# A change to a kernel

A Trainium2 kernel in raw Bass. Each change is traced through the code before it is run; then its result is given, and at the end why.

## The inputs

From the reference program:

~~~python
kernel_name = 'mk_vit_tower_cls_d4_tok_img1024_r4_8cb123'
~~~

The reference program's inputs, by name, type and shape:

~~~text
x: float32 [32, 3, 64, 64]
cls_tok: float32 [1, 1, 256]
L0_tok_W: float32 [256, 768]
L0_tok_b: float32 [256]
L0_tok_pos_emb: float32 [16, 256]
L0_attn_W_q: float32 [256, 256]
L0_attn_W_k: float32 [256, 256]
L0_attn_W_v: float32 [256, 256]
L0_ffn_Wr: float32 [8, 256]
L0_ffn_Wqkv: float32 [8, 256, 384]
L0_ffn_Wo: float32 [8, 128, 256]
L1_attn_W_in: float32 [1024, 256]
L1_attn_conv_w: float32 [512, 1, 4]
L1_attn_conv_b: float32 [512]
L1_attn_A_log: float32 [512, 16]
L1_attn_D: float32 [512]
L1_attn_W_out: float32 [256, 512]
L1_ffn_W1: float32 [8, 256, 1024]
L1_ffn_b1: float32 [8, 1024]
L1_ffn_W2: float32 [8, 1024, 256]
L1_ffn_b2: float32 [8, 256]
L1_ffn_Wr: float32 [256, 8]
L1_ffn_br: float32 [8]
L2_attn_w_down_q: float32 [128, 256]
L2_attn_w_down_kv: float32 [128, 256]
L2_attn_w_up_q: float32 [1024, 128]
L2_attn_w_up_k: float32 [1024, 128]
L2_attn_w_up_v: float32 [1024, 128]
L2_attn_w_out: float32 [256, 1024]
L2_attn_ln_scale: float32 [256]
L2_attn_ln_bias: float32 [256]
L2_ffn_gate_w: float32 [8, 256]
L2_ffn_w1: float32 [8, 256, 1408]
L2_ffn_w2: float32 [8, 1408, 256]
L2_ffn_w3: float32 [8, 256, 1408]
L3_attn_Wq: float32 [256, 256]
L3_attn_Wk: float32 [256, 128]
L3_attn_Wv: float32 [256, 128]
L3_attn_Wo: float32 [256, 256]
L3_attn_lambda_q1: float32 [8]
L3_attn_lambda_k1: float32 [8]
L3_attn_lambda_q2: float32 [8]
L3_attn_lambda_k2: float32 [8]
L3_attn_rms_w: float32 [16]
L3_ffn_W: float32 [32, 256, 256]
L3_ffn_b: float32 [32, 256]
L3_ffn_ids: int32 [8]
L3_ffn_weights: float32 [8]
~~~

## The kernel

This version passes the check below. Parts that the changes do not touch are left out, as marked.

~~~python
from contextlib import ExitStack
import numpy as np
import concourse.bass as bass
from concourse import mybir
F32 = mybir.dt.float32
I32 = mybir.dt.int32
F32R = mybir.dt.float32r
ALU = mybir.AluOpType
ACT = mybir.ActivationFunctionType
AX = mybir.AxisListType
BATCH = 32
SEQ = 17
D = 256
KD = D // 128
TOK = BATCH * SEQ
HALF = TOK // 2
GROUP = 7
TILES = -(-BATCH // GROUP)
ROWS = GROUP * SEQ
WIDTH = [min(GROUP, BATCH - GROUP * i) for i in range(TILES)]
N = [w * SEQ for w in WIDTH]
T0 = [ROWS * i for i in range(TILES)]
PK = 3 * 16 * 16 // 128
E0 = 8
HP = 128
QKVW = 3 * HP + 1
ROT = 32
INNER = 4
STATE = 16
STEPPED = 4
SCANNED = STATE - STEPPED
RINGS = 8
E1, F1C = 8, 8
E2, F2C = 4, 11
UNITS2 = 4 * TILES
# ... lines 36 to 38 left out
LOADED = 4
# ... lines 40 to 42 left out
ACC = 4
HI, LO = 0, 1
PARTS = ((HI, HI), (HI, LO), (LO, HI))
# ... lines 46 to 48 left out
QUADS = BATCH // 4
SLOT = 32
TINY = 2.0 ** -36
ADAPT = 8
LAMBDA_INIT = 0.8 - 0.6 * float(np.exp(-0.3 * 12))
MASKED = -1.0e30
def constants():
# ... lines 56 to 90 left out
    parts["sel"] = np.tile(heads.transpose(2, 1, 0).reshape(SLOT, 256), (4, 1)) * ((1.0 - LAMBDA_INIT) * TINY)
# ... lines 92 to 102 left out
def build(nc, dram, out, stop=99):
    CONST, const_np = constants()
    ctx = ExitStack()
    with ctx:
        sems = {}
        def sem(name):
            if name not in sems:
                sems[name] = ctx.enter_context(nc.semaphore(name))
            return sems[name]
        def sb(name, shape):
            return ctx.enter_context(nc.sbuf_tensor(name, [128] + shape, F32))
# ... lines 114 to 142 left out
        ids = ctx.enter_context(nc.sbuf_tensor("ids", [128, ADAPT], I32))
        PIECE = F2C * D
        HEAD, TAIL = 20912, 2 * PIECE
        assert RING1 * W1C <= 4 * PIECE and RING2 * W2C <= 4 * PIECE
        with nc.sbuf_tensor("ring", [128, 4 * PIECE], F32) as RING:
            with nc.sbuf_tensor("bc", [128, HEAD + TAIL], F32) as BC:
                pass
        RINGR = ctx.enter_context(nc.sbuf_tensor("ring_r", [128, 4 * PIECE], F32R))
        BCR = ctx.enter_context(nc.sbuf_tensor("bc_r", [128, HEAD + TAIL], F32R))
        PS = ctx.enter_context(nc.psum_tensor("PS", [128, 8, 512], F32))
        def const(name):
            a, w = CONST[name]
            return cst[:, a:a + w]
        def carve(region, start, sizes):
            got = []
            for dims in sizes:
                n = int(np.prod(dims))
                v = region[:, start:start + n]
                if len(dims) == 2:
                    v = v.rearrange("p (a b) -> p a b", a=dims[0])
                if len(dims) == 3:
                    v = v.rearrange("p (a b c) -> p a b c", a=dims[0], b=dims[1])
                got.append(v)
                start += n
            return got, start
        ident = const("ident")
# ... lines 169 to 173 left out
        LATE = misc[:, D:900]
# ... lines 175 to 187 left out
        STEP = STEPPED * BATCH
# ... lines 189 to 223 left out
        (q3, xTp, vz3, pd3, w_q3, w_q3r, w_k3, w_k3r, w_v3), end = carve(
            BC, A3, [(KD, BATCH * SLOT), (KD, BATCH * SLOT), (QUADS, 4 * 48), (2, H3 * SLOT), (KD, D), (KD, D),
                     (KD, D), (KD, D), (KD, 128)])
        assert end <= HEAD + TAIL, end
        zero3, _ = carve(BC, A3, [(2 * KD * BATCH * SLOT + QUADS * 192 + 2 * H3 * SLOT,)])
        (kx3, sm3, p3, pt3, ac3, sq3, aT3), end = carve(
            BC, 0, [(KD, 4, TOK), (3, TOK), (3, TOK), (2, H3 * SLOT), (4, HALF), (4, HALF), (KD, TOK)])
        (mx3, rs3, root3, rec3), end = carve(BC, end, [(3, 2 * H3), (3, 2 * H3), (HALF // 2,), (HALF // 2,)])
        assert end <= A3, end
        (rt3, k3), _ = carve(RING, 0, [(4, TOK), (KD, TOK)])
        (rsc, rtmp, rv2, rsel, rw, rt5), _ = carve(
            LATE, 0, [(TILES, 8), (TILES, 8), (TILES, 8), (2 * TILES, 8), (TILES, 8), (TILES, 12)])
        def bc(ap, dims):
            return ap.broadcast_to(dims)
        def four(ap, n):
            return ap.rearrange("p (a b) -> p a b", a=4)[:, :, 0:n]
        def half(a, s):
            return a[:, HALF * s:HALF * (s + 1)]
        def both(bank):
            return PS[:, bank:bank + 2, 0:HALF]
        def across(bank):
            return PS[:, bank:bank + 2, :].rearrange("p b n -> p (b n)")[:, 0:TOK]
        def halves(ap):
            return ap.rearrange("p (s t) -> p s t", s=2)
        def as_f32(ap):
            return ap.bitcast(F32)
        NORMS = ["n0", "n0f", "n1", "n1f", "n2", "n2b", "n2f", "n3", "n3f"]
        FED = [x for x in NORMS if x != "n2"]
        def nth(L, i=0):
            return TILES * NORMS.index(L) + i + 1
        def nth_T(L, i=0):
            return TILES * FED.index(L) + i + 1
        SUMS = ["f0", "m", "a3"]
        def nth_sum(L, i=0):
            return TILES * SUMS.index(L) + i + 1
        def down1_over(engine, q):
            if q % F1C == F1C - 1:
                engine.wait_ge(sem("f1_y"), TILES * (q // F1C + 1))
            else:
                engine.wait_ge(sem("f1_dn"), q + 1 - (q + 1) // F1C)
        def down2_over(engine, q):
            if q % F2C == F2C - 1:
                engine.wait_ge(sem("f2_y"), TILES * (q // F2C + 1))
            else:
                engine.wait_ge(sem("f2_dn"), q + 1 - (q + 1) // F2C)
# ... lines 269 to 272 left out
            def load(dst, name, s, src=None):
                loads[s] = loads.get(s, 0) + 16
                sp.dma_start(dst, dram[name] if src is None else src).then_inc(sem(s), 16)
# ... lines 276 to 341 left out
        def _(pe):
            def mm(dst, lhsT, rhs, start=True, stop=True):
                return nc.tensor.matmul(dst, lhsT, rhs, start=start, stop=stop)
            def norm_T(L):
                for i in range(TILES):
                    pe.wait_ge(sem("norm_xn"), nth(L, i))
                    if i >= 2:
                        pe.wait_ge(sem("norm_xT"), nth_T(L, i - 2))
                    src = yn if L == "n2b" else xn
                    for c in range(KD):
                        last = nc.tensor.transpose(PS[:, i % 2, 128 * c:128 * c + N[i]],
                                                   src[:N[i], i, 128 * c:128 * (c + 1)], ident[:N[i], :N[i]])
                    last.then_inc(sem("norm_tr"), 1)
                pe.wait_ge(sem("norm_xT"), nth_T(L, TILES - 1))
            pe.wait_ge(sem("ld_tok"), 48)
            pe.wait_ge(sem("ld_const"), 16)
            for i in range(TILES):
                o = PS[:N[i], i, 0:D]
                for c in range(PK):
                    mm(o, patch[:, c, T0[i]:T0[i] + N[i]], w_tok[:, c, :], c == 0, False)
                mm(o, const("spread")[0:2 * SEQ, 0:N[i]], pos[0:2 * SEQ, :], False, True).then_inc(sem("t_ps"), 1)
            if stop >= 1:
                norm_T("n0")
# ... lines 365 to 389 left out
                def probs_T(i):
                    pe.wait_ge(sem("a0_p"), i + 1)
                    nc.tensor.transpose(PS[:N[i], i, 128:128 + N[i]], p0[:N[i], i, 0:N[i]],
                                        ident[:N[i], :N[i]]).then_inc(sem("a0_t"), 1)
                def mix(i):
                    pe.wait_ge(sem("a0_pt"), i + 1)
                    mm(PS[:N[i], i, 256:512], pt0[:N[i], i, 0:N[i]], v0[:N[i], i, :]).then_inc(sem("a0_o"), 1)
# ... lines 397 to 401 left out
            if stop >= 2:
# ... lines 403 to 414 left out
                for i in range(TILES):
# ... lines 416 to 420 left out
                    for c in range(KD):
                        mm(PS[:, b, 112 * c:112 * c + w], xn[:N[i], i, 128 * c:128 * c + 128], G[:N[i], i, 0:w])
                    mm(PS[0:SEQ, b, 224:224 + w], const("place")[:N[i], :], G[:N[i], i, 0:w]).then_inc(sem("f0_g"), 1)
                pe.wait_ge(sem("f0_xg"), TILES)
                for gk in range(4):
# ... lines 426 to 491 left out
            def acc(i):
                return PS[:N[i], ACC + i // 2, D * (i % 2):D * (i % 2) + D]
# ... lines 494 to 501 left out
                def up1(C):
                    pe.wait_ge(sem("w_lo"), C + 1)
                    if C >= 2:
                        pe.wait_ge(sem("f1_f"), C - 1)
                    w = [v[:, C % RING1, 0:KD * 128].rearrange("p (k m) -> p k m", k=KD) for v in (hi1, lo1)]
                    for s in range(2):
                        for k in range(KD):
                            for a, b in PARTS:
                                last = mm(PS[:, 2 * (C % 2) + s, 0:HALF], w[a][:, k, :], half(xs1[:, KD * b + k, :], s),
                                          k == 0 and a == b, k == KD - 1 and a == LO)
                    last.then_inc(sem("f1_z"), 1)
# ... lines 513 to 552 left out
            if stop >= 5:
# ... lines 554 to 585 left out
                def scores2(u):
                    i, g = u // 4, u % 4
                    r = slice(T0[i], T0[i] + N[i])
                    if u >= 3:
                        pe.wait_ge(sem("u_sm"), u - 2)
                    pe.wait_ge(sem("a2_qm"), u + 1)
                    for m in range(4):
                        for eo in range(2):
                            last = mm(PS[:N[i], (0, 1, 6)[u % 3], ROWS * m:ROWS * m + N[i]],
                                      qm2[:, 8 * (u % 2) + 2 * m + eo, 0:N[i]], k2[:, 2 * m + eo, r], eo == 0, eo == 1)
                    last.then_inc(sem("u_s"), 1)
                def probs2(u):
                    i = u // 4
                    pe.wait_ge(sem("a2_pn"), u + 1)
                    if u >= 2:
                        pe.wait_ge(sem("u_pt"), u - 1)
                    for hh in range(4):
                        last = nc.tensor.transpose(PS[:N[i], 2 + u % 2, 128 * hh:128 * hh + N[i]],
                                                   p2[:N[i], u % 4, ROWS * hh:ROWS * hh + N[i]], ident[:N[i], :N[i]])
                    last.then_inc(sem("u_t"), 1)
                def mix2(u):
                    i, g = u // 4, u % 4
                    pe.wait_ge(sem("u_pt"), u + 1)
                    if u >= 2:
                        pe.wait_ge(sem("a2_ot"), u - 1)
                    for hh in range(4):
                        q = DH2 * (hh % 2)
                        last = mm(PS[q:q + DH2, 4 + u % 2, 128 * (hh // 2):128 * (hh // 2) + N[i]],
                                  v2[:N[i], i, DH2 * (4 * g + hh):DH2 * (4 * g + hh + 1)],
                                  pt2[:N[i], u % 2, ROWS * hh:ROWS * hh + N[i]])
                    last.then_inc(sem("a2_o"), 1)
                def project2(i):
                    pe.wait_ge(sem("a2_ot"), 4 * (i + 1))
                    if i >= 1:
                        pe.wait_ge(sem("a2_h"), i)
                    for c in range(8):
                        last = mm(PS[:N[i], 7, 0:D], oT2[:, 8 * (i % 2) + c, 0:N[i]], w_o2[:, c, :], c == 0, c == 7)
                    last.then_inc(sem("a2_out"), 1)
# ... lines 624 to 677 left out
            if stop >= 7:
                norm_T("n3")
                pe.wait_ge(sem("ld_a3"), 128)
                pe.wait_ge(sem("a3_zero"), 1)
                for i in range(QUADS):
                    for c in range(KD):
                        last = mm(PS[:, 6 + i // 4, 128 * (i % 4):128 * (i % 4) + 128],
                                  xTp[:, c, 128 * i:128 * i + 128], w_v3[:, c, :], c == 0, c == KD - 1)
                    if i % 4 == 3:
                        last.then_inc(sem("a3_v"), 1)
                for n in range(8):
                    w = ((w_k3, w_k3r), (w_q3, w_q3r))[n // 4][n % 2][:, :, 128 * (n // 2 % 2):128 * (n // 2 % 2) + 128]
                    if n >= 3:
                        pe.wait_ge(sem("a3_rope"), n - 2)
                    for s in range(2):
                        for c in range(KD):
                            last = mm(PS[:, 2 * (n % 3) + s, 0:HALF].rearrange("p (b t) -> p b t", t=SEQ), w[:, c, :],
                                      xTp[:, c, 512 * s:512 * s + 512].rearrange("p (b t) -> p b t", t=SLOT)[:, :, 0:SEQ],
                                      c == 0, c == KD - 1)
                    last.then_inc(sem("a3_pj"), 1)
                pe.wait_ge(sem("a3_rope"), 8)
                pe.wait_ge(sem("a3_kx"), 8)
                pe.wait_ge(sem("a3_q"), 2)
                pe.wait_ge(sem("a3_vz"), QUADS)
                def scores3(u):
                    if u >= 1:
                        pe.wait_ge(sem("u_sm"), UNITS2 + u)
                    for c in range(KD):
                        for z in range(4):
                            for j in range(4):
                                a = (z + j) % 4
                                r = slice(32 * a, 32 * a + 32)
                                b = 4 * u + j
                                last = mm(PS[32 * j:32 * j + 32, a, 68 * c:68 * c + 68].rearrange("p (m k) -> p m k", m=4),
                                          q3[r, c, SLOT * b:SLOT * b + SLOT], kx3[r, c, :, SEQ * b:SEQ * b + SEQ])
                    last.then_inc(sem("u_s"), 1)
                def mix3(u):
                    pe.wait_ge(sem("u_pt"), UNITS2 + u + 1)
                    for c in range(KD):
                        for z in range(4):
                            for j in range(4):
                                a = (z + j) % 4
                                r = slice(32 * j, 32 * j + SEQ)
                                w = 48 * a + 16 * c
                                last = mm(PS[32 * a:32 * a + 32, 4 + j, 34 * u:34 * u + 34].rearrange("p (h q) -> p h q", h=2),
                                          vz3[r, u, w:w + 32],
                                          pt3[r, u % 2, :].rearrange("p (h q) -> p h q", q=SLOT)[:, 4 * a + 2 * c:4 * a + 2 * c + 2, 0:SEQ],
                                          c == 0, c == 1)
                    last.then_inc(sem("a3_o"), 1)
                for u in range(QUADS + 3):
                    if u < QUADS:
                        scores3(u)
                    if u >= 3:
                        mix3(u - 3)
                for j in range(4):
                    if j % 2 == 0:
                        pe.wait_ge(sem("a3_sq"), j // 2 + 1)
                    for hh in range(2):
                        last = mm(PS[32 * j:32 * j + 32, 0, 0:HALF // 2].rearrange("p (i q) -> p i q", q=SEQ),
# ... lines 737 to 755 left out
            if stop >= 8:
# ... lines 757 to 759 left out
                for i in range(TILES):
                    b = 2 + i
                    o = PS[:N[i], b, 0:D]
                    for c in range(KD):
                        mm(o, xT[:, c, T0[i]:T0[i] + N[i]], w_eff[:, c, :], c == 0, False)
                    mm(o, w_arep[0:ADAPT, 0:N[i]], b_adp[0:ADAPT, :], False, True).then_inc(sem("f3_y"), 1)
        @block.gpsimd
        def _(pool):
            done = [0]
            def link(ins):
                done[0] += 1
                ins.then_inc(sem("pool_chain"), 1)
                pool.wait_ge(sem("pool_chain"), done[0])
            def rstd_of(L):
                pool.wait_ge(sem("norm_var"), NORMS.index(L) + 1)
                nc.gpsimd.tensor_tensor(rstd[:ROWS, :], var[:ROWS, :], bc(const("mhalf")[:ROWS, :], [ROWS, TILES]),
                                        ALU.pow).then_inc(sem("norm_rstd"), 1)
            pool.wait_ge(sem("ld_const"), 16)
            rstd_of("n0")
            pool.wait_ge(sem("ld_adp"), 32)
            link(nc.gpsimd.tensor_scalar(w_arep[0:ADAPT, :], const("one")[0:ADAPT, 0:ROWS], w_acol[0:ADAPT, 0:1], 1.0,
                                    ALU.mult, ALU.mult))
            pool.wait_ge(sem("ld_raw"), 16 * ADAPT)
            eff = w_eff[:, :, :].rearrange("p a b -> p (a b)")
            tmp = w_tmp[:, :, :].rearrange("p a b -> p (a b)")
# ... lines 785 to 790 left out
            ins.then_inc(sem("eff"), 1)
            pool.wait_ge(sem("eff"), 1)
            nc.gpsimd.memset(w_tmp[:, 0, 0:1], 0.0).then_inc(sem("eff"), 1)
            for L in ("n0f", "n1"):
                rstd_of(L)
            if stop >= 3:
                pool.wait_ge(sem("f0_done"), 1)
                for c in range(INNER):
                    last = nc.gpsimd.memset(xpad[:, c, :].rearrange("p (b t) -> p b t", b=BATCH)[:, :, 0:3], 0.0)
                last.then_inc(sem("m_pad"), 1)
                for c in range(INNER):
                    pool.wait_ge(sem("m_xc"), c + 1)
                    nc.gpsimd.tensor_tensor(bx[:, c, :], xc[:, c, :], xc[:, c, :], ALU.mult).then_inc(sem("m_bx"), 1)
                pool.wait_ge(sem("m_bx"), INNER)
                for c in range(INNER if STEPPED else 0):
                    ap, hp = a_st[:, c % 2, :, :], h_st[c % 2]
                    b_c = bx[:, c, :].rearrange("p (b t) -> p t b", t=SEQ)
                    many = lambda a: a.rearrange("p (n b) -> p n b", b=BATCH)
                    pool.wait_ge(sem("m_ap"), STEPPED * (c + 1))
                    if c >= 2:
                        pool.wait_ge(sem("m_sp"), c - 1)
                    link(nc.gpsimd.tensor_copy(many(hp[:, 0, :]), bc(b_c[:, 0, :].unsqueeze(1), [128, STEPPED, BATCH])))
                    for t in range(1, SEQ):
# ... lines 814 to 818 left out
                    ins.then_inc(sem("m_hp"), 1)
                    pool.wait_ge(sem("m_hp"), c + 1)
            if stop >= 4:
                for q in range(C1):
                    if q == 3:
                        rstd_of("n1f")
                    pool.wait_ge(sem("w_hi"), q + 1)
                    nc.gpsimd.tensor_tensor(lo1[:, q % RING1, :], raw1[:, q % RING1, :], as_f32(hi1[:, q % RING1, :]),
                                            ALU.subtract).then_inc(sem("w_lo"), 1)
                for L in ("n2", "n2b"):
                    rstd_of(L)
            if stop >= 5:
                for u in range(8):
                    j, pp = u // 4, u % 4
                    pool.wait_ge(sem("a2_r"), u + 1)
                    dst = (q2, k2)[j]
                    t = 4 * (u % 2)
# ... lines 836 to 839 left out
                for u in range(UNITS2 + 1):
                    if u < UNITS2:
                        n = N[u // 4]
                        s = four(sm2[:n, u % 3, :], n)
                        pool.wait_ge(sem("u_mx"), u + 1)
                        nc.gpsimd.tensor_tensor(s, s, bc(o2b[u % 3][:n, :].unsqueeze(2), [n, 4, n]), ALU.subtract)\
                            .then_inc(sem("u_e"), 1)
                    if u >= 1:
                        k = u - 1
                        n = N[k // 4]
                        s = four(p2[:n, k % 4, :], n)
                        pool.wait_ge(sem("a2_rc"), k + 1)
                        nc.gpsimd.tensor_tensor(s, s, bc(o2b[3 + k % 2][:n, :].unsqueeze(2), [n, 4, n]), ALU.mult)\
                            .then_inc(sem("a2_pn"), 1)
            if stop >= 6:
                for q in range(C2):
                    if q == 2:
                        rstd_of("n2f")
                    if q == 6 and stop >= 7:
                        nc.gpsimd.memset(zero3[0], 0.0).then_inc(sem("a3_zero"), 1)
                    pool.wait_ge(sem("w_hi"), C1 + q + 1)
                    nc.gpsimd.tensor_tensor(lo2[:, q % RING2, :], raw2[:, q % RING2, :], as_f32(hi2[:, q % RING2, :]),
                                            ALU.subtract).then_inc(sem("w_lo"), 1)
                rstd_of("n3")
            if stop >= 7:
                for c in range(KD):
                    pool.wait_ge(sem("a3_k"), c + 1)
                    for m in (2, 3):
                        nc.gpsimd.tensor_scalar(kx3[:, c, m, :], k3[:, c, :], const("own")[:, m:m + 1], 1.0,
                                                ALU.mult, ALU.mult).then_inc(sem("a3_kx"), 1)
                for u in range(QUADS + 1):
                    if u < QUADS:
                        s = sm3[:, u % 3, :].rearrange("p (m k) -> p m k", k=SEQ)
                        pool.wait_ge(sem("u_mx"), UNITS2 + u + 1)
                        nc.gpsimd.tensor_tensor(s, s, bc(mx3[:, u % 3, :].unsqueeze(2), [128, 2 * H3, SEQ]), ALU.subtract)\
                            .then_inc(sem("u_e"), 1)
                    if u >= 1:
                        k = u - 1
                        s = p3[:, k % 3, :].rearrange("p (m k) -> p m k", k=SEQ)
                        pool.wait_ge(sem("a3_rs"), k + 1)
                        nc.gpsimd.tensor_tensor(s, s, bc(rs3[:, k % 3, :].unsqueeze(2), [128, 2 * H3, SEQ]), ALU.mult)\
                            .then_inc(sem("a3_pn"), 1)
                rstd_of("n3f")
        @block.scalar
        def _(act):
            A = nc.scalar.activation
            done = [0]
            def link(ins):
                done[0] += 1
                ins.then_inc(sem("act_chain"), 1)
                act.wait_ge(sem("act_chain"), done[0])
            def norm_T(L):
                for i in range(TILES):
                    act.wait_ge(sem("norm_tr"), nth_T(L, i))
                    src = PS[:, i % 2, 0:256].rearrange("p (c n) -> p c n", c=KD)[:, :, 0:N[i]]
                    if L == "n2b":
                        for c in range(KD):
                            ins = A(gT[:, c, T0[i]:T0[i] + N[i]], src[:, c, :], ACT.Identity,
# ... lines 898 to 908 left out
            if stop >= 1:
                norm_T("n0")
                for j in (0, 2):
                    act.wait_ge(sem("a0_qk"), j + 1)
                    A(halves(qk0[:, j, :]), both(2 * j), ACT.Copy).then_inc(sem("a0_q_sb"), 1)
                def exp0(i):
                    act.wait_ge(sem("a0_sm"), i + 1)
                    A(p0[:N[i], i, 0:N[i]], sm0[:N[i], i, 0:N[i]], ACT.Exp, scale=0.0625, bias=mx0[:N[i], i:i + 1],
                      accum_out=sum0[:N[i], i:i + 1]).then_inc(sem("a0_p"), 1)
                def pt0_copy(i):
                    act.wait_ge(sem("a0_t"), i + 1)
                    A(pt0[:N[i], i, 0:N[i]], PS[:N[i], i, 128:128 + N[i]], ACT.Copy).then_inc(sem("a0_pt"), 1)
                exp0(0)
                for i in range(1, TILES):
# ... lines 923 to 925 left out
            if stop >= 2:
# ... lines 927 to 938 left out
                for gk in range(4):
                    act.wait_ge(sem("f0_qkv"), gk + 1)
                    A(qkv[:, gk, :], PS[:, gk, 0:450], ACT.Copy).then_inc(sem("f0_qkv_sb"), 1)
                act.wait_ge(sem("f0_qkv_sb"), 4)
                A(rt[:, 0, 0:4], qkv[:, :, 384], ACT.Sigmoid).then_inc(sem("f0_gate"), 1)
                act.wait_ge(sem("f0_e"), 1)
                A(rt[:, 1, 8:16], rt[:, 1, 0:8], ACT.Exp).then_inc(sem("f0_exp"), 1)
                act.wait_ge(sem("f0_avt"), 1)
                A(avt, PS[:, 4, :].rearrange("p (a b) -> p a b", a=4), ACT.Copy).then_inc(sem("f0_avt_sb"), 1)
                for gk in range(4):
                    act.wait_ge(sem("f0_x"), gk + 1)
                    A(xp[:, gk, :], PS[:, gk, 0:D], ACT.Copy).then_inc(sem("f0_xp"), 1)
            if stop >= 3:
                norm_T("n1")
# ... lines 953 to 975 left out
                def later(a):
                    return a.rearrange("p (b t) -> p b t", t=SEQ)[:, :, 1:]
                def decay(c, n):
                    k = SCANNED * c + n
                    if k >= 3:
                        act.wait_ge(sem("m_hs"), k - 2)
                    A(later(across(2 * (k % 3))), later(delta[:, c, :]), ACT.Exp, scale=al[:, c, n:n + 1])\
                        .then_inc(sem("m_a"), 1)
                def decay_stepped(c):
                    act.wait_ge(sem("m_delta"), c + 1)
                    if c >= 2:
                        act.wait_ge(sem("m_hp"), c - 1)
                    for n in range(STEPPED):
                        A(a_st[:, c % 2, :, BATCH * n:BATCH * (n + 1)].rearrange("p t b -> p b t"), later(delta[:, c, :]),
                          ACT.Exp, scale=al[:, c, SCANNED + n:SCANNED + n + 1]).then_inc(sem("m_ap"), 1)
# ... lines 991 to 1000 left out
            if stop >= 4:
                def high1(q):
                    act.wait_ge(sem(f"ld_g{q // LOADED % 4}"), 16 * (q // RING1 + 1))
                    if q >= RING1:
                        down1_over(act, q - RING1)
                    A(hi1[:, q % RING1, :], raw1[:, q % RING1, :], ACT.Copy).then_inc(sem("w_hi"), 1)
                act.wait_ge(sem("sum_ps"), nth_sum("m", TILES - 1))
                for q in range(PREP1):
# ... lines 1009 to 1027 left out
            if stop >= 5:
                act.wait_ge(sem("ld_f1"), 96)
                norm_T("n2b")
                for j in range(2):
                    act.wait_ge(sem("a2_c"), j + 1)
                    A(halves(cT[:, j, :]), both(2 + 2 * j), ACT.Copy).then_inc(sem("a2_c_sb"), 1)
                for n in range(2 * TILES):
                    i, g = n // 2, n % 2
                    act.wait_ge(sem("a2_v"), n + 1)
                    A(v2[:N[i], i, 512 * g:512 * g + 512], PS[:N[i], n % 8, :], ACT.Copy).then_inc(sem("a2_v_sb"), 1)
                units = 4 * TILES
                def mask2(u):
                    i, g = u // 4, u % 4
                    if u >= 2:
                        act.wait_ge(sem("u_s"), u - 1)
                    A(qm2[:, 8 * (u % 2):8 * (u % 2) + 8, 0:N[i]], q2[:, :, T0[i]:T0[i] + N[i]], ACT.Identity,
                      scale=const("quad")[:, g:g + 1]).then_inc(sem("a2_qm"), 1)
                act.wait_ge(sem("a2_qk_sb"), 16)
                mask2(0)
                mask2(1)
                def exp2(u):
                    i = u // 4
                    act.wait_ge(sem("u_e"), u + 1)
                    if u >= 4:
                        act.wait_ge(sem("u_t"), u - 3)
                    v = lambda b, z: b[:N[i], u % z, :].rearrange("p (a b) -> p a b", a=4)[:, :, 0:N[i]]
                    A(v(p2, 4), v(sm2, 3), ACT.Exp, scale=0.125).then_inc(sem("u_p"), 1)
                def pt2_copy(u):
                    i = u // 4
                    act.wait_ge(sem("u_t"), u + 1)
                    if u >= 2:
                        act.wait_ge(sem("a2_o"), u - 1)
                    A(pt2[:N[i], u % 2, :].rearrange("p (a b) -> p a b", a=4)[:, :, 0:N[i]],
                      PS[:N[i], 2 + u % 2, :].rearrange("p (a b) -> p a b", a=4)[:, :, 0:N[i]], ACT.Copy)\
                        .then_inc(sem("u_pt"), 1)
                def ot2_copy(u):
                    i, g = u // 4, u % 4
                    act.wait_ge(sem("a2_o"), u + 1)
                    if g == 0 and i >= 2:
                        act.wait_ge(sem("a2_out"), i - 1)
                    c = 8 * (i % 2) + 2 * g
                    A(oT2[:, c:c + 2, 0:N[i]],
                      PS[:, 4 + u % 2, 0:256].rearrange("p (a b) -> p a b", a=2)[:, :, 0:N[i]], ACT.Copy).then_inc(sem("a2_ot"), 1)
                for u in range(units + 4):
                    if u < units:
# ... lines 1073 to 1079 left out
            if stop >= 6:
                def high2(q):
                    act.wait_ge(sem(f"ld_g{q // LOADED % 3}"), 16 * (C1 // RING1 + q // RING2 + 1))
                    if q >= RING2:
                        down2_over(act, q - RING2)
                    A(hi2[:, q % RING2, :], raw2[:, q % RING2, :], ACT.Copy).then_inc(sem("w_hi"), 1)
                def high_g(u):
                    C, s = u // 2, u % 2
                    act.wait_ge(sem("f2_g"), u + 1)
                    if C >= SLOTS2 and s == 0:
                        down2_over(act, C - SLOTS2)
                    A(half(h2[:, 2 * (C % SLOTS2) + HI, :], s), act_f2[:, u % 3, :], ACT.Copy).then_inc(sem("f2_hi"), 1)
                act.wait_ge(sem("a2_done"), 1)
                for q in range(PREP2):
# ... lines 1094 to 1098 left out
                    act.wait_ge(sem("f2_z"), u + 1)
                    if u >= 3:
                        act.wait_ge(sem("f2_g"), u - 2)
                    A(sil[:, u % 3, :], PS[:, 2 * (u % 2), 0:HALF], ACT.Silu).then_inc(sem("f2_s"), 1)
                    if u >= 1:
                        high_g(u - 1)
                    if u % 2 == 0 and u // 2 + PREP2 < C2:
                        high2(u // 2 + PREP2)
                high_g(2 * C2 - 1)
            if stop >= 7:
                norm_T("n3")
                act.wait_ge(sem("ld_a3"), 128)
                for i in range(QUADS):
                    act.wait_ge(sem("a3_v"), i // 4 + 1)
                    A(vz3[:, i, :].rearrange("p (a w) -> p a w", a=4).rearrange("p a (c d) -> p a c d", d=VD3)[:, :, 0:3:2, :],
                      PS[:, 6 + i // 4, 128 * (i % 4):128 * (i % 4) + 128].rearrange("p (a c d) -> p a c d", a=4, c=2),
                      ACT.Copy).then_inc(sem("a3_vz"), 1)
                for c in range(KD):
                    act.wait_ge(sem("a3_k"), c + 1)
                    for m in (0, 1):
                        A(kx3[:, c, m, :], k3[:, c, :], ACT.Identity, scale=const("own")[:, m:m + 1]).then_inc(sem("a3_kx"), 1)
                act.wait_ge(sem("a3_lam"), 1)
                A(rt5[:, 0, 2:4], rt5[:, 0, 0:2], ACT.Exp).then_inc(sem("a3_lam_e"), 1)
                A(w_o3[:, :, :], w_o3[:, :, :], ACT.Identity, scale=w_rms[:, 0:1]).then_inc(sem("a3_wo"), 1)
                for u in range(QUADS):
                    act.wait_ge(sem("u_e"), UNITS2 + u + 1)
                    if u >= 3:
                        act.wait_ge(sem("a3_pd"), u - 2)
                    A(p3[:, u % 3, :], sm3[:, u % 3, :], ACT.Exp, scale=float(HD3) ** -0.5).then_inc(sem("u_p"), 1)
                for g in range(2):
                    act.wait_ge(sem("a3_ac"), g + 1)
                    A(sq3[:, 2 * g:2 * g + 2, :], ac3[:, 2 * g:2 * g + 2, :], ACT.Square, scale=TINY).then_inc(sem("a3_sq"), 1)
                act.wait_ge(sem("a3_ss"), 1)
                A(root3, PS[:, 0, 0:HALF // 2], ACT.Sqrt, bias=const("eps3"), scale=1.0 / VD3).then_inc(sem("a3_root"), 1)
            if stop >= 8:
                norm_T("n3f")
        @block.vector
        def _(dve):
            V = nc.vector
            done = [0]
            def link(ins):
                done[0] += 1
                ins.then_inc(sem("dve_chain"), 1)
                dve.wait_ge(sem("dve_chain"), done[0])
            def norm_stats(L, i, src, ready=None):
                if 1 <= i <= TILES:
                    if ready is not None:
                        dve.wait_ge(sem(ready[0]), ready[1])
                    V.bn_stats(st[:N[i - 1], i - 1, :], src[:N[i - 1], i - 1, :]).then_inc(sem("norm_bn"), 1)
                if i >= 2:
                    dve.wait_ge(sem("norm_bn"), nth(L, i - 2))
                    ins = V.bn_aggr(mv[:N[i - 2], i - 2, :], st[:N[i - 2], i - 2, :])
                    if i == TILES + 1:
                        link(ins)
            def norm(L, src, dst, ready=None):
                norm_stats(L, TILES, src, ready)
                norm_stats(L, TILES + 1, src)
                V.tensor_scalar(var[:ROWS, :], mv[:ROWS, :, 1], 1e-5, None, ALU.add).then_inc(sem("norm_var"), 1)
                dve.wait_ge(sem("norm_rstd"), NORMS.index(L) + 1)
                for i in range(TILES):
                    V.tensor_scalar(dst[:N[i], i, :], src[:N[i], i, :], mv[:N[i], i, 0:1], rstd[:N[i], i:i + 1],
                                    ALU.subtract, ALU.mult).then_inc(sem("norm_xn"), 1)
# ... lines 1161 to 1173 left out
            def split_x(L, parts, ready):
                dve.wait_ge(sem("norm_xT"), nth_T(L, TILES - 1))
                link(V.tensor_copy(parts[:, 0:KD, :], xT[:, :, :]))
                V.tensor_tensor(parts[:, KD:2 * KD, :], xT[:, :, :], as_f32(parts[:, 0:KD, :]), ALU.subtract)\
                    .then_inc(sem(ready), 1)
            def add_out(stage, banks, L):
                for i in range(TILES):
                    dve.wait_ge(sem("sum_ps"), nth_sum(stage, i))
                    V.tensor_tensor(h[:N[i], i, :], PS[:N[i], banks[i], 0:D], h[:N[i], i, :], ALU.add)\
                        .then_inc(sem("sum_h"), 1)
                    norm_stats(L, i, h, ("sum_h", nth_sum(stage, i - 1)))
                norm(L, h, xn, ("sum_h", nth_sum(stage, TILES - 1)))
# ... lines 1186 to 1213 left out
            if stop >= 2:
# ... lines 1215 to 1254 left out
                link(V.tensor_reduce(mx, s42, AX.X, ALU.max))
                V.tensor_tensor(s42, s42, bc(mx.unsqueeze(2), [128, 4, 2]), ALU.subtract).then_inc(sem("f0_e"), 1)
                dve.wait_ge(sem("f0_exp"), 1)
                e42 = rt[:, 1, 8:16].rearrange("p (a m) -> p a m", m=2)
# ... lines 1259 to 1280 left out
                def conv(c):
                    dve.wait_ge(sem("m_in"), c + 1)
                    xp_c = xpad[:, c, :].rearrange("p (b t) -> p b t", b=BATCH)
                    o = cv[:, c, :].rearrange("p (b t) -> p b t", b=BATCH)
                    link(V.tensor_scalar(o, xp_c[:, :, 0:SEQ], m_small[:, c, 0:1], None, ALU.mult))
                    for k in range(1, 4):
                        ins = V.scalar_tensor_tensor(o, xp_c[:, :, k:k + SEQ], m_small[:, c, k:k + 1], o,
                                                     ALU.mult, ALU.add)
                        if k < 3:
                            link(ins)
                    ins.then_inc(sem("m_conv"), 1)
                def minus_abs(c):
                    dve.wait_ge(sem("m_xc"), c + 1)
                    V.scalar_tensor_tensor(delta[:, c, :], xc[:, c, :], -1.0, xc[:, c, :], ALU.mult, ALU.min)\
                        .then_inc(sem("m_abs"), 1)
# ... lines 1296 to 1310 left out
                def gate_y(c):
                    dve.wait_ge(sem("m_sp"), c + 1)
                    V.tensor_tensor(halves(cv[:, c, :]), both(6), halves(xc[:, c, :]), ALU.mult).then_inc(sem("m_t1"), 1)
                    dve.wait_ge(sem("m_t1"), c + 1)
                    link(V.tensor_tensor(cv[:, c, :], cv[:, c, :], sres[:, c, :], ALU.mult))
                    V.scalar_tensor_tensor(cv[:, c, :], xc[:, c, :], m_small[:, c, 5:6], cv[:, c, :],
                                           ALU.mult, ALU.add).then_inc(sem("m_y"), 1)
# ... lines 1318 to 1330 left out
            if stop >= 4:
                R = slice(0, ROWS)
# ... lines 1333 to 1340 left out
                def weights1():
                    dve.wait_ge(sem("moe_e"), 1)
                    link(V.tensor_scalar(rt5[R, :, 4], rt5[R, :, 2], 1.0, None, ALU.add))
                    link(V.reciprocal(rt5[R, :, 4], rt5[R, :, 4]))
                    link(V.tensor_tensor(rt5[R, :, 5], rt5[R, :, 2], rt5[R, :, 4], ALU.mult))
                    w3d = lambda a: bc(a.unsqueeze(2), [ROWS, TILES, 8])
                    link(V.tensor_tensor(rtmp[R], sels[0], w3d(rt5[R, :, 4]), ALU.mult))
                    link(V.tensor_tensor(rv2[R], sels[1], w3d(rt5[R, :, 5]), ALU.mult))
                    V.tensor_tensor(rw[R], rtmp[R], rv2[R], ALU.add).then_inc(sem("f1_rw"), 1)
                def split1(C):
                    dve.wait_ge(sem("f1_f"), C + 1)
                    V.tensor_tensor(h1[:, 2 * (C % SLOTS1) + LO, :], act_f1[:, C % 3, :],
                                    as_f32(h1[:, 2 * (C % SLOTS1) + HI, :]), ALU.subtract).then_inc(sem("f1_h"), 1)
                def acc1(e):
                    for i in range(TILES):
                        n = e * TILES + i
                        dve.wait_ge(sem("f1_y"), e * TILES + min(2 * (i // 2) + 2, TILES))
                        if e >= 1 and i == 0:
                            dve.wait_ge(sem("f1_acc"), n)
                        V.scalar_tensor_tensor(h[:N[i], i, :], PS[:N[i], ACC + i // 2, D * (i % 2):D * (i % 2) + D],
                                               rw[:N[i], i, e:e + 1], h[:N[i], i, :], ALU.mult, ALU.add)\
                            .then_inc(sem("f1_acc"), 1)
                        if e == E1 - 1:
                            norm_stats("n2", i, h, ("f1_acc", n))
# ... lines 1365 to 1393 left out
            if stop >= 5:
# ... lines 1395 to 1416 left out
                def soft2(u):
                    i = u // 4
                    n = N[i]
                    dve.wait_ge(sem("u_s"), u + 1)
                    if u >= 3:
                        dve.wait_ge(sem("u_p"), u - 2)
                    if u == 0:
                        dve.wait_ge(sem("a2_qk_sb"), 16)
                    s = sm2[:n, u % 3, :].rearrange("p (a b) -> p a b", a=4)[:, :, 0:n]
                    V.tensor_tensor(s, PS[:n, (0, 1, 6)[u % 3], 0:4 * ROWS].rearrange("p (a b) -> p a b", a=4)[:, :, 0:n],
                                    bc(const("block")[:n, 0:n].unsqueeze(1), [n, 4, n]), ALU.add).then_inc(sem("u_sm"), 1)
                    dve.wait_ge(sem("u_sm"), u + 1)
                    V.tensor_reduce(o2b[u % 3][:n, :], s, AX.X, ALU.max).then_inc(sem("u_mx"), 1)
                def sum2(u):
                    i = u // 4
                    dve.wait_ge(sem("u_p"), u + 1)
                    if u >= 2:
                        dve.wait_ge(sem("a2_pn"), u - 1)
                    r = o2b[3 + u % 2][:N[i], :]
                    link(V.tensor_reduce(r, four(p2[:N[i], u % 4, :], N[i]), AX.X, ALU.add))
                    V.reciprocal(r, r).then_inc(sem("a2_rc"), 1)
                def out2(i):
                    dve.wait_ge(sem("a2_out"), i + 1)
                    V.tensor_tensor(h[:N[i], i, :], PS[:N[i], 7, 0:D], h[:N[i], i, :], ALU.add).then_inc(sem("a2_h"), 1)
                    norm_stats("n2f", i, h, ("a2_h", i))
# ... lines 1442 to 1451 left out
            if stop >= 6:
                R = slice(0, ROWS)
# ... lines 1454 to 1465 left out
                def soft_gate():
                    dve.wait_ge(sem("moe_e"), 2)
                    link(V.tensor_reduce(rt5[R, :, 1], lg, AX.X, ALU.add))
                    link(V.reciprocal(rt5[R, :, 1], rt5[R, :, 1]))
                    link(V.tensor_tensor(lg, lg, w3d(rt5[R, :, 1]), ALU.mult))
                def weights2():
                    link(V.tensor_tensor(rt5[R, :, 4], m[0], m[1], ALU.add))
                    link(V.reciprocal(rt5[R, :, 4], rt5[R, :, 4]))
                    link(V.tensor_tensor(rt5[R, :, 5], m[0], rt5[R, :, 4], ALU.mult))
                    link(V.tensor_tensor(rt5[R, :, 6], m[1], rt5[R, :, 4], ALU.mult))
                    link(V.tensor_tensor(rtmp[R, :, 0:E2], sels[0], w3d(rt5[R, :, 5]), ALU.mult))
                    link(V.tensor_tensor(rv2[R, :, 0:E2], sels[1], w3d(rt5[R, :, 6]), ALU.mult))
                    link(V.tensor_tensor(rw[R, :, 0:E2], rtmp[R, :, 0:E2], rv2[R, :, 0:E2], ALU.add))
                def prod2(u):
                    dve.wait_ge(sem("f2_s"), u + 1)
                    if u >= 3:
                        dve.wait_ge(sem("f2_h"), u - 2)
                    V.tensor_tensor(act_f2[:, u % 3, :], sil[:, u % 3, :], PS[:, 2 * (u % 2) + 1, 0:HALF],
                                    ALU.mult).then_inc(sem("f2_g"), 1)
                def split2(u):
                    C, s = u // 2, u % 2
                    dve.wait_ge(sem("f2_hi"), u + 1)
                    V.tensor_tensor(half(h2[:, 2 * (C % SLOTS2) + LO, :], s), act_f2[:, u % 3, :],
                                    as_f32(half(h2[:, 2 * (C % SLOTS2) + HI, :], s)), ALU.subtract)\
                        .then_inc(sem("f2_h"), 1)
                def acc2(e):
                    for i in range(TILES):
                        n = e * TILES + i
                        dve.wait_ge(sem("f2_y"), e * TILES + min(2 * (i // 2) + 2, TILES))
                        if e >= 1 and i == 0:
                            dve.wait_ge(sem("f2_acc"), n)
                        V.scalar_tensor_tensor(h[:N[i], i, :], PS[:N[i], ACC + i // 2, D * (i % 2):D * (i % 2) + D],
                                               rw[:N[i], i, e:e + 1], h[:N[i], i, :], ALU.mult, ALU.add)\
                            .then_inc(sem("f2_acc"), 1)
                        if e == E2 - 1:
                            norm_stats("n3", i, h, ("f2_acc", n))
# ... lines 1502 to 1519 left out
            if stop >= 7:
                dve.wait_ge(sem("ld_a3"), 128)
                lt = rt5[:, 0, :]
                link(V.tensor_tensor(w_lam[:, 0:3:2, :], w_lam[:, 0:3:2, :], w_lam[:, 1:4:2, :], ALU.mult))
                V.tensor_reduce(lt[:, 0:2], w_lam[:, 0:3:2, :], AX.X, ALU.add).then_inc(sem("a3_lam"), 1)
                grid = lambda a: a.rearrange("p s (b t) -> p s b t", t=SEQ)
                for n in range(4):
                    c = n % 2
                    for z, name in ((0, "cos3"), (1, "sin3")):
                        dve.wait_ge(sem("a3_pj"), 2 * n + z + 1)
                        V.tensor_tensor(grid(halves(rt3[:, 2 * c + z, :])), grid(both(2 * ((2 * n + z) % 3))),
                                        bc(const(name).unsqueeze(1).unsqueeze(1), [128, 2, BATCH // 2, SEQ]), ALU.mult)\
                            .then_inc(sem("a3_rope"), 1)
                    dve.wait_ge(sem("a3_rope"), 2 * n + 2)
                    rows = lambda a: a.rearrange("p (b t) -> p b t", t=SEQ)
                    dst = rows(k3[:, c, :]) if n < 2 else q3[:, c, :].rearrange("p (b t) -> p b t", t=SLOT)[:, :, 0:SEQ]
                    V.tensor_tensor(dst, rows(rt3[:, 2 * c, :]), rows(rt3[:, 2 * c + 1, :]), ALU.add)\
                        .then_inc(sem("a3_k" if n < 2 else "a3_q"), 1)
                    if n == 1:
                        dve.wait_ge(sem("a3_k"), 2)
                dve.wait_ge(sem("a3_lam_e"), 1)
                link(V.tensor_tensor(lt[:, 4:5], lt[:, 2:3], lt[:, 3:4], ALU.subtract))
                link(V.tensor_scalar(lt[:, 4:5], lt[:, 4:5], -1.0, -LAMBDA_INIT, ALU.mult, ALU.add))
                maps = lambda a: a.rearrange("p (m k) -> p m k", k=SEQ)
                def soft3(u):
                    dve.wait_ge(sem("u_s"), UNITS2 + u + 1)
                    if u >= 3:
                        dve.wait_ge(sem("u_p"), UNITS2 + u - 2)
                    s = sm3[:, u % 3, :]
                    V.tensor_tensor(s.rearrange("p (a m k) -> p a m k", a=4, k=SEQ),
                                    PS[:, 0:4, 0:136].rearrange("p a (m k) -> p a m k", k=SEQ),
                                    bc(const("tri").unsqueeze(1).unsqueeze(1), [128, 4, 8, SEQ]), ALU.add).then_inc(sem("u_sm"), 1)
                    dve.wait_ge(sem("u_sm"), UNITS2 + u + 1)
                    V.tensor_reduce(mx3[:, u % 3, :], maps(s), AX.X, ALU.max).then_inc(sem("u_mx"), 1)
                def sum3(u):
                    dve.wait_ge(sem("u_p"), UNITS2 + u + 1)
                    r = rs3[:, u % 3, :]
                    link(V.tensor_reduce(r, maps(p3[:, u % 3, :]), AX.X, ALU.add))
                    link(V.reciprocal(r, r))
                    w = r.rearrange("p (h w) -> p h w", w=2)[:, :, 1]
                    V.tensor_scalar(w, w, lt[:, 4:5], None, ALU.mult).then_inc(sem("a3_rs"), 1)
                def diff3(u):
                    dve.wait_ge(sem("a3_pn"), u + 1)
                    if u == 0:
                        dve.wait_ge(sem("a3_zero"), 1)
                    if u >= 2:
                        dve.wait_ge(sem("u_pt"), UNITS2 + u - 1)
                    p = p3[:, u % 3, :].rearrange("p (h w k) -> p h w k", w=2, k=SEQ)
                    V.tensor_tensor(pd3[:, u % 2, :].rearrange("p (h k) -> p h k", k=SLOT)[:, :, 0:SEQ],
                                    p[:, :, 0, :], p[:, :, 1, :], ALU.add).then_inc(sem("a3_pd"), 1)
                    dve.wait_ge(sem("a3_pd"), u + 1)
                    if u >= 2:
                        dve.wait_ge(sem("a3_o"), u - 1)
                    V.transpose(pt3[:, u % 2, :], pd3[:, u % 2, :]).then_inc(sem("u_pt"), 1)
                for u in range(QUADS + 2):
                    if u < QUADS:
                        soft3(u)
                    if 1 <= u <= QUADS:
                        sum3(u - 1)
                    if u >= 2:
                        diff3(u - 2)
                dve.wait_ge(sem("a3_o"), QUADS)
                for g in range(2):
                    V.tensor_scalar(ac3[:, 2 * g:2 * g + 2, :], PS[:, 4 + 2 * g:6 + 2 * g, 0:HALF], 2.0 ** 97, -(2.0 ** 97),
                                    ALU.min, ALU.max).then_inc(sem("a3_ac"), 1)
                dve.wait_ge(sem("a3_root"), 1)
                link(V.reciprocal(rec3, root3))
# ... lines 1587 to 1602 left out
def arrange(x):
# ... lines 1604 to 1609 left out
    def rows(w, k):
        w = np.asarray(w)
        return w.reshape(k, 128, w.shape[1]).transpose(1, 0, 2)
    def chunks(experts, per, ups, down):
        parts = [np.asarray(w)[:experts].reshape(experts, KD, 128, per, 128).transpose(0, 3, 2, 1, 4)
                 .reshape(experts * per, 128, KD * 128) for w in ups]
        parts.append(np.asarray(down)[:experts].reshape(experts * per, 128, D))
        w = np.concatenate(parts, 2)
        return w.reshape(-1, LOADED, 128, w.shape[2]).transpose(0, 2, 1, 3).reshape(len(w) // LOADED, 128, -1)
# ... lines 1619 to 1641 left out
    def pairs(w):
        w = np.asarray(w).reshape(4, 4, 32, 2, 128).transpose(4, 0, 3, 1, 2)
        return w.reshape(128, 8, 128)
# ... lines 1645 to 1650 left out
    def turned(w):
        return w.reshape(D, -1, 2, HD3 // 2)[:, :, ::-1].reshape(D, -1)
# ... lines 1653 to 1661 left out
    g["w_rms"] = np.tile(np.asarray(x["L3_attn_rms_w"]), 8)[:, None]
# ... lines 1663 to 1669 left out
def kernel(**inputs):
    import concourse.bacc as bacc
    from concourse.bass_utils import run_bass_kernel_spmd
    nc = bacc.Bacc("TRN2", target_bir_lowering=False, num_devices=1)
    arrays = arrange(inputs)
    dram = {n: nc.dram_tensor(n + "_dram", a.shape, mybir.dt.from_np(a.dtype), kind="ExternalInput").ap()
            for n, a in arrays.items()}
    out = nc.dram_tensor("out", (TOK, D), F32, kind="ExternalOutput").ap()
    build(nc, dram, out)
    r = run_bass_kernel_spmd(nc, [{n + "_dram": a for n, a in arrays.items()}], core_ids=[0])
    return r.results[0]["out"].reshape(BATCH, SEQ, D)
~~~

## The check

Each version is built for the chip and then run in the instruction-level simulator with its race detector on. The run must end, and the outputs must be finite and agree with the reference within bounds. A version can fail by a data race, a semaphore race, a deadlock, NaN or inf, wrong values, a read of memory that it has not written, or a refusal by the build. The simulator fills memory that was never written with NaN and refuses most reads of bytes that still belong to an earlier tile.

## Change 1, to the kernel above

~~~diff
--- before.py
+++ after.py
@@ -702,14 +702,20 @@
                 def scores3(u):
                     if u >= 1:
                         pe.wait_ge(sem("u_sm"), UNITS2 + u)
+                        pe.wait_ge(sem("u_mx"), UNITS2 + u)
+                    for a in range(4):
+                        mm(PS[:, a, 0:136].rearrange("p (m k) -> p m k", k=SEQ), ident,
+                           bc(const("tri").unsqueeze(1), [128, 8, SEQ]))
                     for c in range(KD):
                         for z in range(4):
                             for j in range(4):
                                 a = (z + j) % 4
                                 r = slice(32 * a, 32 * a + 32)
                                 b = 4 * u + j
-                                last = mm(PS[32 * j:32 * j + 32, a, 68 * c:68 * c + 68].rearrange("p (m k) -> p m k", m=4),
-                                          q3[r, c, SLOT * b:SLOT * b + SLOT], kx3[r, c, :, SEQ * b:SEQ * b + SEQ])
+                                last = nc.tensor.matmul(
+                                    PS[32 * j:32 * j + 32, a, 68 * c:68 * c + 68].rearrange("p (m k) -> p m k", m=4),
+                                    q3[r, c, SLOT * b:SLOT * b + SLOT], kx3[r, c, :, SEQ * b:SEQ * b + SEQ],
+                                    start=False, stop=True, skip_group_check=True)
                     last.then_inc(sem("u_s"), 1)
                 def mix3(u):
                     pe.wait_ge(sem("u_pt"), UNITS2 + u + 1)
@@ -870,6 +876,7 @@
                 for u in range(QUADS + 1):
                     if u < QUADS:
                         s = sm3[:, u % 3, :].rearrange("p (m k) -> p m k", k=SEQ)
+                        pool.wait_ge(sem("u_sm"), UNITS2 + u + 1)
                         pool.wait_ge(sem("u_mx"), UNITS2 + u + 1)
                         nc.gpsimd.tensor_tensor(s, s, bc(mx3[:, u % 3, :].unsqueeze(2), [128, 2 * H3, SEQ]), ALU.subtract)\
                             .then_inc(sem("u_e"), 1)
@@ -1120,7 +1127,15 @@
                 act.wait_ge(sem("a3_lam"), 1)
                 A(rt5[:, 0, 2:4], rt5[:, 0, 0:2], ACT.Exp).then_inc(sem("a3_lam_e"), 1)
                 A(w_o3[:, :, :], w_o3[:, :, :], ACT.Identity, scale=w_rms[:, 0:1]).then_inc(sem("a3_wo"), 1)
+                def scores3(u):
+                    act.wait_ge(sem("u_s"), UNITS2 + u + 1)
+                    if u >= 3:
+                        act.wait_ge(sem("u_p"), UNITS2 + u - 2)
+                    A(sm3[:, u % 3, :].rearrange("p (a k) -> p a k", a=4), PS[:, 0:4, 0:136], ACT.Copy).then_inc(sem("u_sm"), 1)
+                scores3(0)
                 for u in range(QUADS):
+                    if u + 1 < QUADS:
+                        scores3(u + 1)
                     act.wait_ge(sem("u_e"), UNITS2 + u + 1)
                     if u >= 3:
                         act.wait_ge(sem("a3_pd"), u - 2)
@@ -1544,13 +1559,10 @@
                 def soft3(u):
                     dve.wait_ge(sem("u_s"), UNITS2 + u + 1)
                     if u >= 3:
-                        dve.wait_ge(sem("u_p"), UNITS2 + u - 2)
-                    s = sm3[:, u % 3, :]
-                    V.tensor_tensor(s.rearrange("p (a m k) -> p a m k", a=4, k=SEQ),
-                                    PS[:, 0:4, 0:136].rearrange("p a (m k) -> p a m k", k=SEQ),
-                                    bc(const("tri").unsqueeze(1).unsqueeze(1), [128, 4, 8, SEQ]), ALU.add).then_inc(sem("u_sm"), 1)
-                    dve.wait_ge(sem("u_sm"), UNITS2 + u + 1)
-                    V.tensor_reduce(mx3[:, u % 3, :], maps(s), AX.X, ALU.max).then_inc(sem("u_mx"), 1)
+                        dve.wait_ge(sem("u_e"), UNITS2 + u - 2)
+                    V.tensor_reduce(mx3[:, u % 3, :].rearrange("p (a m) -> p a m", a=4),
+                                    PS[:, 0:4, 0:136].rearrange("p a (m k) -> p a m k", k=SEQ), AX.X, ALU.max)\
+                        .then_inc(sem("u_mx"), 1)
                 def sum3(u):
                     dve.wait_ge(sem("u_p"), UNITS2 + u + 1)
                     r = rs3[:, u % 3, :]
~~~

### Trace

1. Hunks in order, no judgement.
 - PE `scores3`: for u>=1 adds a wait on `u_mx`. Four matmuls of `ident` by broadcast `tri` write columns 0:136 of banks 0..3. The 32 score matmuls become `start=False`.
 - Pool: adds a wait `u_sm >= UNITS2+u+1` before the subtract on `sm3[:, u%3]`.
 - ACT: a new `scores3(u)` copies PS banks 0..3, columns 0:136, to `sm3[:, u%3]` and increments `u_sm`. It runs one unit ahead of the Exp.
 - DVE `soft3`: the add and its waits on `u_p` and `u_sm` go. `tensor_reduce` max now reads PS banks 0..3 directly into `mx3[:, u%3]`, with wait `u_e >= UNITS2+u-2` for u>=3.
 Constants: TILES=5, UNITS2=20, QUADS=8, SEQ=17, H3=16 (implied by 2*H3=4*8 maps).

2. Mask matmul shapes. The output `PS[:, a, 0:136]` is 8 by 17, and the moving operand is `tri` [128,17] broadcast to [128,8,17]. That is 136 columns, 544 bytes, inside one 2 KiB bank. The removed add broadcast the same `tri` over 128 partitions, so it has 128 rows. `constants` is partly left out, so the width of `ident` is not printed; nothing printed contradicts 128. Both operands sit in `cst`, and PE has waited on `ld_const` at 16. The matmul is fp32 to PSUM. Identity times mask returns tri: finite zero products plus 0 or about -1e30.

3. Does `start=False` add to the mask, once? The PSUM page of the Trainium skill says that `first_mm` clears the bank's bits over the written quadrants, and that any matmul write sets its columns. The mask matmul has M=128, so all four quadrants have bits set on columns 0:136. For c=0, z=0 the pairs (j,a) are (0,0),(1,1),(2,2),(3,3). For z=1 they are (0,1),(1,2),(2,3),(3,0). Over z all sixteen pairs occur once, on columns 0:68; c=1 covers 68:136. Each element gets exactly one score on top of tri, which equals the old sum. At u=7 the same holds, because the mask matmul starts again.

4. Do the row tiles collide? Score matmuls into bank a always use rows 32a..32a+31, so one bank sees one 32-row tile. The full-row mask matmul comes first, and matmuls start and complete in program order. `mix3` uses banks 4..7. No fault is shown here.

5. Are banks 0..3 overwritten too early? At u=1 PE waits `u_sm>=21` and `u_mx>=21`: the copy and the reduce of unit 0 are done. At u=4 both thresholds are 24, at u=7 both are 27. At u=0 the former occupants are projections read by DVE, closed by `a3_rope` at 8. WAR is closed on both readers.

6. `sm3` and `mx3` slots. ACT copy of u=3 writes slot 0 after `u_p>=21`, Exp(0)'s increment, and Exp(0) followed Pool's subtract of 0. At u=7 it waits 25, which is Exp(4) on slot 1. Pool's subtract waits `u_sm>=u+21` for the copied bytes and `u_mx>=u+21` for the maximum. DVE reduce of u=3 overwrites `mx3` slot 0 after `u_e>=21`, Pool's subtract of 0; at u=7 it waits 25, the subtract of 4. First use by ACT follows `u_s>=21`, which PE gives only after `a3_rope` 8, `a3_kx` 8, `a3_q` 2 and `a3_vz` 8, so earlier tenants have drained through those engines. The bytes of both buffers are ordered.

7. Can `u_sm` be met by different increments? Counts 1..20 come from DVE in the attention of stage 5, which waits on each itself. ACT's 21..28 follow `u_s>=21`, after later DVE work. They are ordered, and PE and Pool wait on thresholds that only ACT reaches. No semaphore race.

8. Could ACT's look-ahead deadlock? ACT runs copy 0, copy 1, Exp 0, copy 2, Exp 1, copy 3, Exp 2, copy 4, Exp 3. Copy 4 needs PE scores 4, which stands behind `mix3(0)`, hence `u_pt>=21`, hence `diff3(0)`. DVE reaches `diff3(0)` after `sum3(1)`, which needs Exp 1, already issued. Scores 4 also needs `u_mx>=24`, the reduce of 3, in the next DVE trip; it needs `u_e>=21` only. Exp 3 needs `a3_pd>=1`, from `diff3(0)`. For the last trips, copy 7 needs `mix3(3)`, so `diff3(3)`, after `sum3(4)`, which needs Exp 4; ACT issued Exp 4 two trips before. At u=7 the look-ahead is guarded off. The schedule ends.

9. Values: ACT Copy of fp32 leaves the scores alone, and the reduce takes the maximum of the same PSUM numbers. Exp then sees the same differences. The reduce has one PSUM tensor input and an fp32 SBUF output; the ACT copy reads PSUM at fp32. Both are legal.

10. What orders the two new PSUM readers against each other? ACT: `act.wait_ge(sem("u_s"), UNITS2 + u + 1)`, then it reads `PS[:, 0:4, 0:136]`. DVE: `dve.wait_ge(sem("u_s"), UNITS2 + u + 1)`, then `V.tensor_reduce` over the same `PS[:, 0:4, 0:136]`. At u=0 both wait for 21, raised by PE's last score matmul. ACT has no wait on `u_mx` before copy 0, and DVE has none on `u_sm`. `u_p` and `u_e` bind them only to unit u-3. At u=3: ACT waits `u_s>=24` and `u_p>=21`; DVE `u_s>=24` and `u_e>=21`; still no edge between copy 3 and reduce 3. At u=7 likewise. Both sweep the four banks on all 128 partitions.

11. Does read against read matter? No byte changes, so a purely byte-wise view is clean. The PSUM page warns otherwise: no two of TensorE, ScalarE and VectorE may access one bank and quadrant at once. ScalarE read with VectorE read raised the collision error in every measured run and mostly returned wrong data. Other printed code keeps them apart: Silu reads bank `2*(u%2)` and `prod2` bank `2*(u%2)+1`, while `acc1` waits until both tiles of a bank are finished. Before the change only DVE read banks 0..3 here. Nothing removes the conflict, and both are released by the same increment.

12. Weighing: mask accumulation, slot reuse, counts and the pipeline all close. The remaining fault is the unordered pair of ScalarE and VectorE reads on banks 0..3, first met at u=0 and repeated for all eight units. The only doubt is whether the detector counts two reads as a bank conflict. The forecast is a PSUM bank conflict between ACT's copy and DVE's reduce.

Verdict before the run: it fails with a data race (chance of passing: 33 in 100).

### Result

The version failed with a data race.

~~~text
PsumBankConflict: PSUM bank conflict (core 0): Activation READ(PS) and the earlier DVE READ(PS) both use PSUM bank 0, partitions 0-31, and nothing orders them: the earlier instruction is DVE instruction #857 and engine Activation is only synchronized with DVE instructions through #854.
Prior Instruction I-10235 : DVE TensorReduce wait:S[u_s]>=21 out=[dt.float32@bc_set+11904:[[26544, 128], [1, 32]]] in=[dt.float32@PS_set:[[4096, 128], [512, 4], [17, 8], [1, 17]]] op=AluOpType.max axis=AxisListType.X  update:S[u_mx]++1
Current Instruction I-8408 : ACT Activation wait:S[u_s]>=21 out=[dt.float32@bc_set+4352:[[26544, 128], [1, 544]]] in=[dt.float32@PS_set:[[4096, 128], [512, 4], [1, 136]], 0, 1, 0] func=ActivationFunctionType.Copy  update:S[u_sm]++1
~~~

## Trying a fix

Step 10 found this, and steps 11 and 12 weighed it: Activation's Copy and DVE's TensorReduce (#857) both wait `u_s`>=21 and read PS bank 0; Activation is synchronized only through #854. ACT's copy must wait for that unit's `u_mx`; reversing the order would need `u_sm` in `soft3`.

~~~diff
--- before.py
+++ after.py
@@ -1132,4 +1132,5 @@
                     if u >= 3:
                         act.wait_ge(sem("u_p"), UNITS2 + u - 2)
+                    act.wait_ge(sem("u_mx"), UNITS2 + u + 1)
                     A(sm3[:, u % 3, :].rearrange("p (a k) -> p a k", a=4), PS[:, 0:4, 0:136], ACT.Copy).then_inc(sem("u_sm"), 1)
                 scores3(0)
~~~

Copy u now follows reduce u, and reduce u+1 follows copy u through PE's `u_sm` wait and `u_s`. The new risk is deadlock: copy u+1 precedes Exp u, but `soft3(u+1)` needs only `sum3(u-1)` and `diff3(u-2)` before it, hence Exp u-1, already issued. `u_mx` keeps its single incrementer. A values or detector fault hidden behind the first conflict remains possible but less likely. Chance of passing: 86 in 100.

The patched version passed the check.

The run confirms that the `u_mx` wait cures the fault in the check, though no chip ran the patched version. It gives up the overlap of copy and reduce within a unit, and makes PE's and Pool's own `u_mx` waits unneeded. A `u_sm` wait in `soft3` was the other place. The forecast's "needs only" falls short: `soft3(u+1)` also waits for `u_s`, and from unit 3 for `u_e`.

## Why change 1 failed

The Trainium skill's PSUM page gives the rule: two engines may not be in one bank and quadrant together, even when both only read. Before the change only DVE read these banks here, and ACT worked on `sm3`. On a chip the harm comes when the two reads are in one bank and quadrant at the same time: that page measured the collision error (status 1004) and mostly wrong data for colliding readers.

The trace in hindsight. The forecast was right: step 10 decided it and step 11 supplied the rule. One detail in step 8 is false: the reduce of unit 3 "needs `u_e>=21` only"; `soft3` also waits `u_s>=24`. Its conclusion that the schedule ends is unaffected, and the patched version, which adds an edge from each reduce to its copy, ends too. The result settles step 12's doubt: the detector does count two reads as a bank conflict. Step 2 left the width of `ident` to left-out lines. The patched version keeps the mask matmuls and `start=False`, so it supports steps 2 and 3 in the simulator.

To carry over. When a consumer is moved from an SBUF copy back to the PSUM source, check that it is ordered against the engine making the copy, by bank and quadrant, even if both only read.
